# A change to a kernel

A Trainium2 kernel in raw Bass. Each change is traced through the code before it is run; then its result is given, and at the end why.

## The kernel

This version passes the check below. Parts that the changes do not touch are left out, as marked.

~~~python
from contextlib import ExitStack
import numpy as np
import concourse.bass as bass
from concourse import mybir
F32 = mybir.dt.float32
U8 = mybir.dt.uint8
I32 = mybir.dt.int32
ALU = mybir.AluOpType
ACT = mybir.ActivationFunctionType
AX = mybir.AxisListType.X
P = 128
B, S = 128, 64
T = B * S
# ... lines 14 to 17 left out
class Scope:
# ... lines 19 to 24 left out
    def sb(self, name, shape, dt=F32):
        return self.ctx.enter_context(self.nc.sbuf_tensor(f"{self.name}_{name}", shape, dt))
    def sbs(self, name, shape, dt=F32):
        return [self.sb(f"{name}{u}", shape, dt) for u in range(self.flights)]
    def psum(self, name):
        return [self.ctx.enter_context(self.nc.psum_tensor(f"{self.name}_{name}{u}", [P, 8 // self.flights, BANK],
                                                           F32)) for u in range(self.flights)]
    def sem(self, name):
        self.semaphores.append(self.nc.alloc_semaphore(f"{self.name}_{name}"))
        return self.semaphores[-1]
# ... lines 35 to 48 left out
    def __init__(self, s, name, width, k, mean, var, eps, after=None):
# ... lines 50 to 95 left out
    for _, _, step, at in sorted(steps, key=lambda s: s[:2]):
# ... lines 97 to 106 left out
def staggered(turns, period, *steps):
    for _, j, m in sorted((m * period + place, j, m) for j, (place, _) in enumerate(steps) for m in range(turns)):
        steps[j][1](m)
def interleaved(*groups):
    order = sorted((start + (m - first) * period + place, g, j, m) for g, (first, turns, start, period, steps) in enumerate(groups)
                   for j, (place, _) in enumerate(steps) for m in range(first, first + turns))
    for _, g, j, m in order:
        groups[g][4][j][1](m)
# ... lines 115 to 142 left out
def mha(nc, k, name, cross, w, col, scale, at, out_mult=1.0, has_wo=True, add_q=False, bias=None,
        rowmask=None, centred=True, arriving=None, early=None, ahead=(), in_place=False):
    CT = 256
    NB, NT = CT // S, T // CT
    with ExitStack() as ctx:
# ... lines 148 to 162 left out
        ps = ctx.enter_context(nc.psum_tensor(f"{name}_ps", [P, 8, BANK], F32))
        loaded, bias_loaded, zeroed, w_steps, weights, bk_ready, bo_mm, bo_ready = (s.sem(x) for x in (
            "loaded", "bias_loaded", "zeroed", "w_steps", "weights", "bk_ready", "bo_mm", "bo_ready"))
# ... lines 166 to 172 left out
        block = ctx.enter_context(nc.Block())
        xres, cols = k["x"], k["cols"]
        src = k["ctx"] if cross else xres
        PERIOD, place = at
# ... lines 177 to 272 left out
        def _(pe):
# ... lines 274 to 289 left out
            def values(t):
# ... lines 291 to 444 left out
                    dve.tensor_tensor(wx[:], W[3][:], k["center"][:], ALU.add).then_inc(weights, 1)
# ... lines 446 to 517 left out
def wide_mha(nc, k, name, cross, w, col, scale, at, out_mult=1.0, has_wo=True, add_q=False, bias=None,
        rowmask=None, centred=True, arriving=None, early=None, ahead=(), by_dve=()):
    CT = 256
    NB, NT = CT // S, T // CT
    with ExitStack() as ctx:
# ... lines 523 to 537 left out
        ps = ctx.enter_context(nc.psum_tensor(f"{name}_ps", [P, 8, BANK], F32))
        loaded, bias_loaded, zeroed, w_steps, weights, bk_ready, bo_mm, bo_ready = (s.sem(x) for x in (
            "loaded", "bias_loaded", "zeroed", "w_steps", "weights", "bk_ready", "bo_mm", "bo_ready"))
# ... lines 541 to 548 left out
        block = ctx.enter_context(nc.Block())
        xres, cols = k["x"], k["cols"]
        src = k["ctx"] if cross else xres
        PERIOD, place = at
# ... lines 553 to 806 left out
                    dve.tensor_tensor(wx[:], W[3][:], k["center"][:], ALU.add).then_inc(weights, 1)
# ... lines 808 to 871 left out
def quantised_ffn(nc, k, early):
    CT, NS, HT = 512, 4, 4
    NT, CLOSE_AFTER = T // CT, 5
    with ExitStack() as ctx:
# ... lines 876 to 886 left out
        ps = ctx.enter_context(nc.psum_tensor("L0_ffn_ps", [P, 8, BANK], F32))
        round_set, w_abs, w_total, w_steps, w_ready = (s.sem(x) for x in (
            "round_set", "w_abs", "w_total", "w_steps", "w_ready"))
# ... lines 890 to 895 left out
        block = ctx.enter_context(nc.Block())
        xres, ident = k["x"], k["ident"]
# ... lines 898 to 915 left out
        def _(pool):
            def hidden_back(half):
                def step(t):
                    u = t % 2
                    pool.wait_ge(aq_half[half], t + 1)
                    for j in (2 * half, 2 * half + 1):
                        m = pool.tensor_scalar(aq[u][:, j, :], aq[u][:, j, :], ROUND, qinv[u][:, 1, j:j + 1],
                                               ALU.subtract, ALU.mult)
                    m.then_inc(aq_ready[half], 1)
                return step
            staggered(NT, 14.4, (33.5, hidden_back(0)), (35.7, hidden_back(1)))
        @block.tensor
        def _(pe):
# ... lines 929 to 980 left out
            def contract(t):
                pe.wait_ge(aT_ready[0], t + 1)
                pe.wait_ge(aT_ready[1], t + 1)
                if t >= 1:
                    pe.wait_ge(var_ready, t)
                if t >= CLOSE_AFTER + 1:
                    pe.wait_ge(closed, t - CLOSE_AFTER)
                for a in range(HT):
                    m = pe.matmul(ps[:, 7, :], w2[:, a, :], aT[t % 2][:, a, :], start=(a == 0), stop=(a == HT - 1))
                m.then_inc(y_mm, 1)
# ... lines 991 to 1010 left out
        def _(act):
# ... lines 1012 to 1018 left out
            def quantise_tokens(t):
# ... lines 1020 to 1023 left out
                for j in range(NS):
                    m = act.activation(xq[u][:, j, :], ps[:, 6, j * P:(j + 1) * P], ACT.Identity, bias=half_round[:],
                                       scale=qs[u][:, 0, j:j + 1])
# ... lines 1027 to 1173 left out
def linear_attention(nc, k, early, col):
    CT, NS = 512, 4
    NB, NT = CT // S, T // CT
    with ExitStack() as ctx:
# ... lines 1178 to 1183 left out
        kv, at = s.sbs("kv", [P, 2, NS, P]), s.sbs("at", [P, CT])
        ra, sa, h, rb, sb = (s.sbs(n, [P, CT]) for n in ("ra", "sa", "h", "rb", "sb"))
        ps = ctx.enter_context(nc.psum_tensor("L1_attn_ps", [P, 8, BANK], F32))
        w_steps, w_ready, c_mm, c_ready = (s.sem(n) for n in ("w_steps", "w_ready", "c_mm", "c_ready"))
# ... lines 1188 to 1195 left out
        block = ctx.enter_context(nc.Block())
        xres, ident, cols = k["x"], k["ident"], k["cols"]
# ... lines 1198 to 1202 left out
        def _(pool):
            def scale_keys(t):
                pool.wait_ge(ks_ready, t + 1)
                pool.tensor_tensor(fk[t % 2][:], fk[t % 2][:], ks[t % 2][:], ALU.mult).then_inc(k_ready, 1)
            staggered(NT, 10.5, (0.0, scale_keys))
        @block.tensor
        def _(pe):
# ... lines 1210 to 1212 left out
            def keys(t):
# ... lines 1214 to 1220 left out
            def values(t):
# ... lines 1222 to 1340 left out
            dve.tensor_scalar(turned[:], k["center"][:], cc("gamma"), None, ALU.mult).then_inc(w_ready, 1)
# ... lines 1342 to 1404 left out
def routed_experts(nc, k, d, name, early, ahead=()):
    gated = name == "L1_ffn"
    NE, NT, RING = 8, T // P, 8
    SLOTS = 2 * NT + NE
    TURNS = SLOTS // RING
    F = d[name + "_up"].shape[2]
    FT = -(-F // P)
    rows = [min(P, F - P * a) for a in range(FT)]
    UP = 2 * F if gated else F
    CT, NQ, QT = 4 * P, T // (4 * P), 4
    xrows = nc.dram_tensor(name + "_xrows", (T, P), F32, kind="Internal").ap()
    yrows = nc.dram_tensor(name + "_yrows", ((2 * NT + SLOTS) * P, P), F32, kind="Internal").ap()
    with ExitStack() as ctx:
# ... lines 1418 to 1424 left out
        iota, ticket, before, total_of, resets, dump, rank = (
# ... lines 1426 to 1449 left out
        ps = s.psum("ps")
# ... lines 1451 to 1462 left out
        half_sum, weighed, mixed, xc_mm, sq_ready, var_mm, ln_ready, rs_ready, closed = (s.sem(x) for x in (
            "half_sum", "weighed", "mixed", "xc_mm", "sq_ready", "var_mm", "ln_ready", "rs_ready", "closed"))
        block = ctx.enter_context(nc.Block())
        xres, ident = k["x"], k["ident"]
# ... lines 1467 to 1495 left out
        def _(pool):
            pool.wait_ge(table, 2)
            for v in range(4):
                pool.wait_ge(row_stored[v], 16 * len(parts3[v::4]))
            def gather(t):
                if t >= RING:
                    pool.wait_ge(x_mm, t - RING + 1)
                pool.indirect_dma_start(xg[t % RING][:], None, xrows,
                                        bass.IndirectOffsetOnAxis(ap=take[:, t:t + 1], axis=0)) \
                    .then_inc(gathered[t % RING], 16)
            def scatter(t):
                pool.wait_ge(y_ready, t + 2)
                pool.indirect_dma_start(yrows, bass.IndirectOffsetOnAxis(ap=put[:, t:t + 1], axis=0),
                                        yo[t % RING][:], None).then_inc(scattered[t % RING], 16)
            staggered(SLOTS, 1, (0, gather), (8.5, scatter))
        @block.tensor
        def _(pe):
# ... lines 1513 to 1520 left out
            for c, hot in enumerate((hot1, hot2)):
                pe.wait_ge(hot_ready, c + 1)
                flat = hot[:].rearrange("p e j -> p (e j)")
# ... lines 1524 to 1533 left out
            def tokens(t):
                pe.wait_ge(gathered[t % RING], 16 * (t // RING + 1))
                pe.wait_ge(xT_ready, t + 1)
                pe.transpose(ps[0][:, 3, 0:P], xg[t % RING][:], ident[:]).then_inc(x_mm, 1)
# ... lines 1538 to 1551 left out
            def contract(t):
                u = t % 2
                at = pe.value_load(bias_at[0:1, t:t + 1], min_val=0, max_val=(NE - 1) * P)
                if t == 0:
                    pe.wait_ge(centered, 1)
                pe.wait_ge(mT_ready[u], t // 2 + 1)
                pe.wait_ge(y_ready, t + 1)
                for a in range(FT):
                    g = pe.matmul(ps[1][:, 3, 0:P], mT[u][0:rows[a], a * P:(a + 1) * P],
                                  down[a][:, bass.ds(at, P)], start=(a == 0), stop=(a == FT - 1))
                g.then_inc(y_mm, 1)
# ... lines 1563 to 1668 left out
        def _(dve):
# ... lines 1670 to 1805 left out
            def mix(q):
# ... lines 1807 to 1818 left out
                z.then_inc(mixed, 1)
            def close(q):
                dve.wait_ge(rs_ready, q + 1)
                dve.tensor_tensor(xres[:, q * CT:(q + 1) * CT], ps[q // 2 % 2][:, q % 2, :], rs[q % 3], ALU.mult) \
                    .then_inc(closed, 1)
            staggered(NQ, 2.7, (0, mix), (8.0, close))
def rwkv(nc, k, d, ahead=()):
    NL, CT = 4, 512
    NT, NB, S1, FT = T // CT, CT // S, S + 1, 4
    TURNS, PERIOD = NL * NT, 17.9
    END, END_PERIOD = TURNS * PERIOD + -1.0, 7.184657726639579
    LOW, GAP, RANGE = -1e38, 40.0, -40.0
    with ExitStack() as ctx:
# ... lines 1832 to 1838 stand in the diff
                                  s.sb("cold", [P, NL, 2]))
        rate, decay = s.sb("rate", [P, NL]), s.sb("decay", [P, NL, NB, S])
        wo_mean, lnf, endw = s.sb("wo_mean", [P, NL]), s.sb("lnf", [P, 1]), s.sb("endw", [P, P])
        sqa, rsa, sqb, rsb = (s.sb(x, [P, CT]) for x in ("sqa", "rsa", "sqb", "rsb"))
# ... lines 1843 to 1853 stand in the diff
        ab_arg, ab_ready, g_raw, g_arg, g_ready, bv_ready, den_ready, num_ready, gv_ready, top, low, low_r = (
            s.sem(x) for x in ("ab_arg", "ab_ready", "g_raw", "g_arg", "g_ready", "bv_ready", "den_ready", "num_ready",
# ... lines 1856 to 1872 stand in the diff
            return t.rearrange("p b t -> p (b t)")
        @block.sync
        def _(sp):
            wkvro, cols = d["L2_attn_wkvro"], d["L2_attn_col"]
            sp.dma_start(col[:], cols.rearrange("l p j -> p l j")).then_inc(col_loaded, 16)
            sp.dma_start(lnf[:], d["L2_attn_lnf"]).then_inc(col_loaded, 16)
# ... lines 1879 to 1885 stand in the diff
            for stage in ahead:
# ... lines 1887 to 1896 stand in the diff
                    pe.wait_ge(ln1, m)
                pe.matmul(ps[:, 0, :], avg[:], sqa[:], start=True, stop=True).then_inc(var1_mm, 1)
            def mixed_in(bank, j, l):
                pe.matmul(ps[:, bank, :], now[:, 3 * l + j, :], hp1[:, :, 1:S1], start=True, stop=False)
                return pe.matmul(ps[:, bank, :], old[:, 3 * l + j, :], hp1[:, :, 0:S], start=False, stop=True)
            def keys(m):
                pe.wait_ge(h1, m + 1)
                if m % NT == 0:
                    pe.wait_ge(ready, m // NT + 1)
                    pe.wait_ge(w_loaded[m // NT], 16 * LOADS)
# ... lines 1907 to 1910 left out
            def values(m):
                pe.wait_ge(h1, m + 1)
# ... lines 1913 to 1916 left out
            def receptance(m):
                pe.wait_ge(rmixed, m + 1)
                if m:
                    pe.wait_ge(rc, m)
                pe.matmul(ps[:, 4, :], now[:, 3 * at(m)[0] + 2, :], rmix[:], start=True, stop=True).then_inc(r_mm, 1)
            def output(m):
                pe.wait_ge(wkv, m + 1)
                if m:
                    pe.wait_ge(ln2, m)
                pe.matmul(ps[:, 1, :], wo[:, at(m)[0], :], gv[:], start=True, stop=True).then_inc(o_mm, 1)
            def variance2(m):
                pe.wait_ge(sq2, m + 1)
                pe.matmul(ps[:, 1, :], avg[:], sqb[:], start=True, stop=True).then_inc(var2_mm, 1)
            def hidden(m, half):
                pe.wait_ge(mixed, m + 1)
                if half:
                    pe.wait_ge(relu, 2 * m + 1)
                elif m:
                    pe.wait_ge(xc3, m)
                for a in (2 * half, 2 * half + 1):
                    r = pe.matmul(ps[:, 5 + a % 2, :], wck[:, at(m)[0], a * P:(a + 1) * P], mix[:], start=True, stop=True)
# ... lines 1938 to 1950 stand in the diff
                    r = pe.matmul(ps[:, 7, :], wcv[:, at(m)[0], a, :], rl[:, a, :], start=(a == 0), stop=(a == FT - 1))
                r.then_inc(vv_mm, 1)
            def centred(m):
                pe.wait_ge(z, m + 1)
                pe.matmul(ps[:, 5, :], center[:], er2[:], start=True, stop=True).then_inc(z_mm, 1)
            def end_sum(m):
                e = m - TURNS
                bank = 2 + e % 2
                pe.wait_ge(h1, m + 1)
                if e == 0:
                    pe.wait_ge(ab_arg, TURNS)
                    pe.wait_ge(g_raw, TURNS)
                elif e == 1:
                    pe.wait_ge(bv_ready, TURNS)
                    pe.wait_ge(gv_ready, TURNS)
                else:
                    pe.wait_ge(eclosed, e - 1)
                pe.matmul(ps[:, bank, :], center[:], xres[:, e * CT:(e + 1) * CT], start=True, stop=False)
                pe.matmul(ps[:, bank, :], endw[:], hp1[:, :, 1:S1], start=False, stop=True).then_inc(er_mm, 1)
            def end_variance2(m):
                e = m - TURNS
                pe.wait_ge(esq2, e + 1)
                if e:
                    pe.wait_ge(eln2, e)
# ... lines 1975 to 2003 stand in the diff
                    act.wait_ge(h1, m)
                act.activation(rsa[:], ps[:, 0, :], ACT.Ln, bias=eps).then_inc(ln1, 1)
                act.wait_ge(ln1, m + 1)
                act.activation(rsa[:], rsa[:], ACT.Exp, scale=-0.5).then_inc(rs1, 1)
            def half_mixed_r(m):
                l = at(m)[0]
                act.wait_ge(h1, m + 1)
                if m % NT == 0:
                    act.wait_ge(ready, m // NT + 1)
                if m:
                    act.wait_ge(r_mm, m)
                act.activation(flat(rmix[:]), hp1[:, :, 1:S1], ACT.Identity, scale=tnow[:, l, 2:3]).then_inc(half_rmix, 1)
            def exp_r(m):
                act.wait_ge(rc, m + 1)
                act.activation(er[:], er[:], ACT.Exp, scale=-1.0).then_inc(er_exp, 1)
            def ln_r(m):
                act.wait_ge(er_exp, m + 1)
                act.activation(er[:], er[:], ACT.Ln, bias=1.0).then_inc(er_ready, 1)
            def exp_ab(m):
# ... lines 2023 to 2025 left out
            def exp_g(m):
                act.wait_ge(g_arg, m + 1)
                act.activation(ex[:, 0, :, 1:S], ex[:, 0, :, 1:S], ACT.Exp).then_inc(g_ready, 1)
            def ln_denominator(m):
                act.wait_ge(low, m + 1)
                if m:
                    act.wait_ge(wkv, m)
                act.activation(tokens(dl[:]), dn[:], ACT.Ln).then_inc(ln_low, 1)
            def reciprocal(m):
                act.wait_ge(low_r, m + 1)
                act.activation(tokens(dl[:]), tokens(dl[:]), ACT.Exp, scale=-1.0).then_inc(rec, 1)
            def square2(m):
                act.wait_ge(xc2, m + 1)
                if m:
                    act.wait_ge(var2_mm, m)
                act.activation(sqb[:], xw[:, at(m)[1]], ACT.Square).then_inc(sq2, 1)
            def rstd2(m):
                act.wait_ge(var2_mm, m + 1)
                if m:
                    act.wait_ge(h2, m)
                act.activation(rsb[:], ps[:, 1, :], ACT.Ln, bias=eps).then_inc(ln2, 1)
                act.wait_ge(ln2, m + 1)
                act.activation(rsb[:], rsb[:], ACT.Exp, scale=-0.5).then_inc(rs2, 1)
            def half_mixed(m):
                l = at(m)[0]
                act.wait_ge(h2, m + 1)
# ... lines 2052 to 2065 stand in the diff
            def ln_rr(m):
                act.wait_ge(er2_exp, m + 1)
                act.activation(er2[:], er2[:], ACT.Ln, bias=1.0).then_inc(er2_ln, 1)
            def sigmoid_rr(m):
                act.wait_ge(er2_ln, m + 1)
                act.activation(er2[:], er2[:], ACT.Exp, scale=-1.0).then_inc(er2_ready, 1)
            def end_square2(m):
                e = m - TURNS
# ... lines 2074 to 2076 left out
                else:
                    act.wait_ge(r_mm, TURNS)
                act.activation(rmix[:], ps[:, 2 + e % 2, :], ACT.Square).then_inc(esq2, 1)
            def end_rstd2(m):
                e = m - TURNS
                act.wait_ge(evar2, e + 1)
                if e:
                    act.wait_ge(eclosed, e)
                else:
                    act.wait_ge(ab_arg, TURNS)
                    act.wait_ge(g_raw, TURNS)
# ... lines 2088 to 2102 stand in the diff
                dve.memset(t[:, :, 0:1], 0.0)
            for j, first_token in enumerate((1.0, 0.0, 1.0)):
                dve.memset(ex[:, j, :, 0:1], first_token)
            dve.memset(flat(dn[:])[:, :, 0:1], 1.0)
            dve.memset(decay[:], 0.0).then_inc(w_steps, 1)
            steps = [1]
            def then(instruction):
                steps[0] += 1
# ... lines 2111 to 2115 left out
            dve.wait_ge(rate_exp, 1)
            dve.wait_ge(col_loaded, 32)
            then(dve.tensor_scalar(rate[:], rate[:], -1.0, None, ALU.mult))
            then(dve.tensor_tensor(tnow[:], col[:, :, 1:4], each(col[:, :, 0:1], [P, NL, 3]), ALU.mult))
            then(dve.tensor_tensor(told[:], each(col[:, :, 0:1], [P, NL, 3]), tnow[:], ALU.subtract))
            then(dve.tensor_tensor(cnow[:], col[:, :, 7:9], each(col[:, :, 6:7], [P, NL, 2]), ALU.mult))
            then(dve.tensor_tensor(cold[:], each(col[:, :, 6:7], [P, NL, 2]), cnow[:], ALU.subtract))
            then(dve.tensor_scalar(endw[:], center[:], lnf[:, 0:1], None, ALU.mult))
            for l in range(NL):
                then(dve.tensor_scalar(decay[:, l, :, :], decay[:, l, :, :], rate[:, l:l + 1], None, ALU.add))
            then(dve.memset(decay[:, :, :, 0:1].rearrange("p l b o -> p (l b) o"), LOW))
            def prepare(l):
                dve.wait_ge(w_loaded[l], 16 * LOADS)
# ... lines 2129 to 2136 stand in the diff
                dve.sem_inc(ready, 1)
            prepare(0)
            def normal1(m):
                dve.wait_ge(rs1, m + 1)
                if m > TURNS:
                    dve.wait_ge(er_mm, m - TURNS)
                elif m:
# ... lines 2144 to 2150 stand in the diff
                dve.scalar_tensor_tensor(flat(rmix[:]), hp1[:, :, 0:S], told[:, l, 2:3], flat(rmix[:]), ALU.mult, ALU.add) \
                    .then_inc(rmixed, 1)
            def clamp_r(m):
                dve.wait_ge(r_mm, m + 1)
                if m:
                    dve.wait_ge(low_r, m)
                dve.tensor_scalar(er[:], ps[:, 4, :], RANGE, None, ALU.max).then_inc(rc, 1)
            def running_max(m):
# ... lines 2159 to 2162 left out
                dve.tensor_tensor_scan(tokens(mm[:]), tokens(decay[:, at(m)[0], :, :]), ps[:, 2, :], LOW, ALU.add, ALU.max) \
                    .then_inc(mx, 1)
            def exponents_ab(m):
                l = at(m)[0]
                dve.wait_ge(mx, m + 1)
                if m:
                    dve.wait_ge(num_ready, m)
                    dve.wait_ge(den_ready, m)
                dve.scalar_tensor_tensor(ex[:, 1, :, 1:S], mm[:, :, 0:S - 1], rate[:, l:l + 1], mm[:, :, 1:S], ALU.add, ALU.subtract)
                dve.tensor_tensor(ex[:, 2, :, 1:S], flat(ps[:, 2, :])[:, :, 1:S], mm[:, :, 1:S], ALU.subtract).then_inc(ab_arg, 1)
            def exponent_g(m):
# ... lines 2174 to 2180 left out
            def clamp_g(m):
                dve.wait_ge(g_raw, m + 1)
                dve.tensor_scalar(ex[:, 0, :, 1:S], ex[:, 0, :, 1:S], GAP, None, ALU.min).then_inc(g_arg, 1)
            def weighted(m):
# ... lines 2185 to 2189 left out
            def scan_den(m):
                dve.wait_ge(ab_ready, m + 1)
                if m:
                    dve.wait_ge(low, m)
                dve.tensor_tensor_scan(tokens(den[:]), tokens(ex[:, 1, :, :]), tokens(ex[:, 2, :, :]), 0.0, ALU.mult, ALU.add) \
                    .then_inc(den_ready, 1)
            def scan_num(m):
                dve.wait_ge(bv_ready, m + 1)
                if m:
                    dve.wait_ge(top, m)
                dve.tensor_tensor_scan(tokens(num[:]), tokens(ex[:, 1, :, :]), tokens(bv[:]), 0.0, ALU.mult, ALU.add) \
                    .then_inc(num_ready, 1)
            def bonus(m):
                dve.wait_ge(g_ready, m + 1)
                dve.wait_ge(v_mm, m + 1)
                if m:
                    dve.wait_ge(o_mm, m)
                dve.tensor_tensor(flat(gv[:]), ex[:, 0, :, :], flat(ps[:, 3, :]), ALU.mult).then_inc(gv_ready, 1)
            def numerator(m):
# ... lines 2209 to 2241 stand in the diff
                    dve.wait_ge(z_mm, m)
                dve.tensor_scalar(er2[:], ps[:, 7, :], -40.0, None, ALU.max).then_inc(rrc, 1)
            def gated(m):
                dve.wait_ge(er2_ready, m + 1)
                dve.wait_ge(vv_mm, 2 * m + 2)
                dve.tensor_tensor(er2[:], er2[:], ps[:, 7, :], ALU.mult).then_inc(z, 1)
            def residual2(m):
                dve.wait_ge(z_mm, m + 1)
                dve.tensor_tensor(xw[:, at(m)[1]], xw[:, at(m)[1]], ps[:, 5, :], ALU.add).then_inc(xc3, 1)
            def end_close(m):
                e = m - TURNS
                dve.wait_ge(ers2, e + 1)
# ... lines 2254 to 2266 stand in the diff
    SCALE = float(P) ** -0.5
    with ExitStack() as ctx:
        s = Scope(nc, ctx, "L2_xattn")
        W, w_mean, bo = early.tile["w"], s.sb("w_mean", [P, 1]), s.sb("bo", [P, 1])
        length, lengthf = early.tile["length"], s.sb("lengthf", [P, S])
        iota_q, iota_k = early.tile["iota_q"], early.tile["iota_k"]
        qm = s.sb("qm", [P, S])
        masks, E, PT = s.sbs("masks", [P, NP, S]), s.sbs("E", [P, NP, S]), s.sbs("PT", [P, 2, P])
        ct = [s.sb(f"ct{v}", [P, 2, 2, P]) for v in range(RING)]
        mx, z, rz = s.sbs("mx", [P, NP]), s.sbs("z", [P, NP]), s.sbs("rz", [P, NP])
        at, sq, rs = s.sbs("at", [P, CT]), s.sbs("sq", [P, CT]), s.sbs("rs", [P, CT])
        ps = ctx.enter_context(nc.psum_tensor("L2_xattn_ps", [P, 8, BANK], F32))
        w_steps, weights, b_mm, b_ready, mask_steps = (s.sem(x) for x in (
            "w_steps", "weights", "b_mm", "b_ready", "mask_steps"))
# ... lines 2281 to 2287 left out
        block = ctx.enter_context(nc.Block())
        xres, cres, ident, cols = k["x"], k["ctx"], k["ident"], k["cols"]
        tokens = d["ctx_tokens"]
# ... lines 2291 to 2293 left out
        def _(sp):
            for stage in ahead:
                stage.load(sp)
            for t in range(NT):
                if t >= RING:
                    sp.wait_ge(o_mm, t - RING + 1)
                for j in range(2):
                    for half in range(2):
                        b = t * NB + 4 * j + 2 * half
                        sp.dma_start(ct[t % RING][64 * half:64 * half + 64, j, :, :],
                                     tokens[b:b + 2].rearrange("b k f -> k b f")).then_inc(ct_loaded[t % RING], 16)
        @block.gpsimd
        def _(pool):
            def weigh(t):
                u = t % 2
                pool.wait_ge(rz_ready, t + 1)
                pool.tensor_tensor(E[u][:], E[u][:], rz[u][:].rearrange("p (a o) -> p a o", o=1).to_broadcast([P, NP, S]),
                                   ALU.mult).then_inc(p_ready, 1)
            staggered(NT, 4.4, (9.7, weigh))
# ... lines 2313 to 2454 left out
def joint_attention(nc, k, early, col):
    CT, NB, HP, DJ = 256, 4, 4, 64
    INNER = 2 * HP * DJ
    NT = T // CT
    with ExitStack() as ctx:
        s = Scope(nc, ctx, "L3_xattn")
        wq, wk1, wk2, wv1, wv2, wo = (early.tile[n] for n in ("wq", "wk1", "wk2", "wv1", "wv2", "wo"))
# ... lines 2462 to 2468 left out
        ps = ctx.enter_context(nc.psum_tensor("L3_xattn_ps", [P, 8, BANK], F32))
# ... lines 2470 to 2478 left out
        block = ctx.enter_context(nc.Block())
        xres, cres, ident, cols = k["x"], k["ctx"], k["ident"], k["cols"]
# ... lines 2481 to 2501 left out
        def flat(banks):
            return banks.rearrange("p a c -> p (a c)")
        @block.gpsimd
        def _(pool):
            def normalise(j):
                def step(t):
                    u = t % 2
                    pool.wait_ge(rz_ready[j], t + 1)
                    pool.tensor_tensor(E[u][:, j], E[u][:, j],
                                       rz[u][:, j].rearrange("p (a o) -> p a o", o=1).to_broadcast([P, 8, P]),
                                       ALU.mult).then_inc(norm_ready[j], 1)
                return step
            staggered(NT, 16.6, (26.8, normalise(0)), (40.8, normalise(1)))
        @block.tensor
        def _(pe):
# ... lines 2517 to 2525 left out
            def values(j, sem):
# ... lines 2527 to 2726 left out
def slot_experts(nc, k, d, col, out, stored):
    CT, NP, NS, NE, FT = 512, 4, 16, 16, 4
    NB, NT, HELD = CT // S, T // CT, 8
    SCALE = DH ** -0.5
    cols, xres, ident = k["cols"], k["x"], k["ident"]
# ... lines 2732 to 2753 left out
def slot_gather(nc, k, d, cc, x_of, slots, load_expert, ecol, ecol_loaded):
    CT, NP, NS = 512, 4, 16
    NB, NT, HELD = CT // S, T // CT, 8
    SCALE = DH ** -0.5
    xres, ident = k["x"], k["ident"]
    with ExitStack() as ctx:
# ... lines 2760 to 2769 left out
        D, half = s.sbs("D", [P, NB, 8, NS]), s.sbs("half", [P, NB, 4, NS])
        ps = ctx.enter_context(nc.psum_tensor("L3_gather_ps", [P, 8, BANK], F32))
# ... lines 2772 to 2776 left out
        block = ctx.enter_context(nc.Block())
        @block.sync
        def _(sp):
            for tile, n in zip(W, "qkvo"):
                sp.dma_start(tile[:], d["L3_ffn_d_W" + n]).then_inc(loaded, 16)
            sp.dma_start(slotT[:], d["L3_ffn_slotT"]).then_inc(loaded, 16)
            sp.dma_start(rows[:], d["const_head_rows"]).then_inc(loaded, 16)
            sp.dma_start(diag[:], d["const_half_rows"]).then_inc(loaded, 16)
            sp.dma_start(ecol[:], d["L3_ffn_ecol"].rearrange("e p j -> p e j")).then_inc(ecol_loaded, 16)
            for e in range(HELD):
                load_expert(sp, e)
        @block.gpsimd
        def _(pool):
            def weigh(t):
                u = t % 2
                pool.wait_ge(rz_ready, t + 1)
                e3 = E[u][:].rearrange("p t b k -> p (t b) k")
                pool.tensor_tensor(e3, e3, rz[u][:].rearrange("p (a o) -> p a o", o=1).to_broadcast([P, 2 * NB, S]), ALU.mult) \
                    .then_inc(p_ready, 1)
            def add_halves(t):
                u = t % 2
                pool.wait_ge(d_ready, t + 1)
                if t >= 2:
                    pool.wait_ge(y_mm, t - 1)
                pool.tensor_tensor(half[u][:], D[u][:, :, 0:4, :], D[u][:, :, 4:8, :], ALU.add).then_inc(half_ready, 1)
            staggered(NT, 7.0, (11.2, weigh), (25.2, add_halves))
        @block.tensor
        def _(pe):
# ... lines 2805 to 2821 left out
            def values(t):
# ... lines 2823 to 2860 left out
        def _(act):
            act.preload_act_table(ACT.Exp)
            def copy_values(t):
                act.wait_ge(v_mm, t + 1)
                if t >= 2:
                    act.wait_ge(o_mm, t - 1)
                act.activation(Vt[t % 2][:].rearrange("p a c -> p (a c)"), ps[:, 6, :], ACT.Copy).then_inc(v_ready, 1)
            def exponentials(t):
                act.wait_ge(sub_ready, t + 1)
                for j in range(2):
                    m = act.activation(E[t % 2][:, j], E[t % 2][:, j], ACT.Exp, bias=shift[:, j, 0:1])
                m.then_inc(exp_ready, 1)
            def copy_turned(t):
                act.wait_ge(t_mm, t + 1)
                if t >= 2:
                    act.wait_ge(o_mm, t - 1)
                act.activation(PT[t % 2][:].rearrange("p j b c -> p j (b c)"), ps[:, 2:4, :], ACT.Copy).then_inc(pt_ready, 1)
            staggered(NT, 7.0, (6.0, copy_values), (0.0, exponentials), (11.4, copy_turned))
# ... lines 2879 to 2935 left out
def slot_mlps(nc, k, slots, load_expert, w, w_loaded, ecol, ecol_loaded, ahead):
    NS, NE, FT, HELD, NQ = 16, 16, 4, 8, 4
    w1, wg, w2 = w
    with ExitStack() as ctx:
# ... lines 2940 to 2943 left out
        ps = ctx.enter_context(nc.psum_tensor("L3_mlps_ps", [P, 8, BANK], F32))
# ... lines 2945 to 2948 left out
        block = ctx.enter_context(nc.Block())
        flat = slots[:].rearrange("p s b -> p (s b)")
        h_flat = hn[:].rearrange("p s b -> p (s b)")
        @block.sync
        def _(sp):
            ahead.load(sp)
            for e in range(HELD, NE):
                sp.wait_ge(y_mm, e - HELD + 1)
                load_expert(sp, e)
        @block.tensor
        def _(pe):
# ... lines 2960 to 2976 left out
            def contract(e):
                pe.wait_ge(m_ready, e + 1)
                if e >= 2:
                    pe.wait_ge(closed, e - 1)
                for a in range(FT):
                    r = pe.matmul(ps[:, 4 + e % 2, 0:B], w2[e % HELD][:, a, :], m[e % 2][:, a * B:(a + 1) * B],
                                  start=(a == 0), stop=(a == FT - 1))
                r.then_inc(y_mm, 1)
# ... lines 2985 to 3010 left out
        def _(dve):
# ... lines 3012 to 3015 left out
            def scale(e):
# ... lines 3017 to 3033 left out
def slot_combine(nc, k, early, cc, x_of, slots, out, stored):
    CT, NP, NS = 512, 4, 16
    NB, NT = CT // S, T // CT
# ... lines 3037 to 3048 left out
        at, sq, rs = s.sbs("at", [P, CT]), s.sbs("sq", [P, CT]), s.sbs("rs", [P, CT])
        ps = ctx.enter_context(nc.psum_tensor("L3_combine_ps", [P, 8, BANK], F32))
        w_steps, weights, b_mm, b_ready, k2_mm, v2_mm, k2_ready, v2_ready = (s.sem(x) for x in (
            "w_steps", "weights", "b_mm", "b_ready", "k2_mm", "v2_mm", "k2_ready", "v2_ready"))
# ... lines 3053 to 3058 left out
        block = ctx.enter_context(nc.Block())
        @block.sync
        def _(sp):
            for q in range(OUT_PIECES):
                c = slice(q * T // OUT_PIECES, (q + 1) * T // OUT_PIECES)
                sp.wait_ge(closed, (q + 1) * NT // OUT_PIECES)
                sp.dma_start(out[:, c], k["x"][:, c]).then_inc(stored, 16)
            sp.wait_ge(stored, 16 * OUT_PIECES)
# ... lines 3067 to 3254 left out
def program(nc, d, col, out):
    with ExitStack() as ctx:
# ... lines 3257 to 3267 left out
            def _(sp):
                for n in FIRST:
                    sp.dma_start(k[n][:], d["const_" + n]).then_inc(first, 16)
                sp.dma_start(k["cols"][:], d["cols"]).then_inc(first, 16)
                sp.wait_ge(first, 16 * (len(FIRST) + 1))
# ... lines 3273 to 3281 left out
        with ExitStack() as front:
# ... lines 3283 to 3290 left out
            gated = Early(nc, front, "L1_ffn_early", **expert_weights("L1_ffn", d["L1_ffn_up"].shape[2]))
# ... lines 3292 to 3304 left out
        with ExitStack() as middle:
# ... lines 3306 to 3314 left out
            joint = Early(nc, middle, "L3_xattn_early",
                          wo=([P, 4, P], F32, d["L3_xattn_Wo"].rearrange("(a p) o -> p a o", p=P)),
# ... lines 3317 to 3422 left out
~~~

## The check

Each version is built for the chip and then run in the instruction-level simulator with its race detector on. The run must end, and the outputs must be finite and agree with the reference within bounds. A version can fail by a data race, a semaphore race, a deadlock, NaN or inf, wrong values, a read of memory that it has not written, or a refusal by the build. The simulator fills memory that was never written with NaN and refuses most reads of bytes that still belong to an earlier tile.

## Change 1, to the kernel above

~~~diff
--- before.py
+++ after.py
@@ -1832,7 +1832,7 @@
         s = Scope(nc, ctx, "L2_attn", flights=1)
         xw = s.sb("xw", [P, T])
         now, old = s.sb("now", [P, NL * 3, P]), s.sb("old", [P, NL * 3, P])
-        rnow, rold = s.sb("rnow", [P, NL, P]), s.sb("rold", [P, NL, P])
+        rnow = s.sb("rnow", [P, NL, P])
         wo, wck, wcv = s.sb("wo", [P, NL, P]), s.sb("wck", [P, NL, FT * P]), s.sb("wcv", [P, NL, FT, P])
         col = s.sb("col", [P, NL, 9])
         tnow, told, cnow, cold = (s.sb("tnow", [P, NL, 3]), s.sb("told", [P, NL, 3]), s.sb("cnow", [P, NL, 2]),
@@ -1843,11 +1843,10 @@
         hp1, hp2 = s.sb("hp1", [P, NB, S1]), s.sb("hp2", [P, NB, S1])
         mm, num, den, dl = (s.sb(x, [P, NB, S]) for x in ("mm", "num", "den", "dl"))
         ex, bv = s.sb("ex", [P, 3, NB, S]), s.sb("bv", [P, NB, S])
-        gv, dn, er, er2, mix, rmix = (s.sb(x, [P, CT]) for x in ("gv", "dn", "er", "er2", "mix", "rmix"))
+        gv, dn, er, er2, mix, rmix, rmix2 = (s.sb(x, [P, CT]) for x in ("gv", "dn", "er", "er2", "mix", "rmix", "rmix2"))
         rl = s.sb("rl", [P, FT, CT])
         ps = s.psum("ps")[0]
-        col_loaded, w_steps, rate_exp, ready, c_mm, entered = (s.sem(x) for x in (
-            "col_loaded", "w_steps", "rate_exp", "ready", "c_mm", "entered"))
+        col_loaded, w_steps, rate_exp, ready = (s.sem(x) for x in ("col_loaded", "w_steps", "rate_exp", "ready"))
         w_loaded = [s.sem(f"w_loaded{l}") for l in range(NL)]
         sq1, var1_mm, ln1, rs1, h1, k_mm, v_mm, r_mm, rc, er_exp, er_ready, mx = (s.sem(x) for x in (
             "sq1", "var1_mm", "ln1", "rs1", "h1", "k_mm", "v_mm", "r_mm", "rc", "er_exp", "er_ready", "mx"))
@@ -1856,17 +1855,20 @@
                                "gv_ready", "top", "low", "low_r"))
         ln_low, rec, wkv, o_mm, xc2, sq2, var2_mm, ln2, rs2, h2, half_mix, mixed = (s.sem(x) for x in (
             "ln_low", "rec", "wkv", "o_mm", "xc2", "sq2", "var2_mm", "ln2", "rs2", "h2", "half_mix", "mixed"))
-        half_rmix, rmixed = s.sem("half_rmix"), s.sem("rmixed")
-        kka_mm, kkb_mm, rr_mm, relu, sr, vv_mm, rrc, er2_exp, er2_ln, er2_ready, z, z_mm, xc3 = (s.sem(x) for x in (
-            "kka_mm", "kkb_mm", "rr_mm", "relu", "sr", "vv_mm", "rrc", "er2_exp", "er2_ln", "er2_ready", "z", "z_mm",
-            "xc3"))
+        half_rmix, rmixed, half_rmix2, rmixed2 = (s.sem(x) for x in ("half_rmix", "rmixed", "half_rmix2", "rmixed2"))
+        kka_mm, kkb_mm, rr_mm, relu, sra, srb, vv_mm, rrc, er2_exp, er2_ln, er2_ready, z, z_mm, xc3 = (s.sem(x) for x in (
+            "kka_mm", "kkb_mm", "rr_mm", "relu", "sra", "srb", "vv_mm", "rrc", "er2_exp", "er2_ln", "er2_ready", "z",
+            "z_mm", "xc3"))
         er_mm, esq2, evar2, eln2, ers2, eclosed = (s.sem(x) for x in ("er_mm", "esq2", "evar2", "eln2", "ers2", "eclosed"))
         block = ctx.enter_context(nc.Block())
         xres, center, avg, eps = k["x"], k["center"], k["avg"], k["eps5"]
-        LOADS = 7
+        LOADS = 6
         def at(m):
             l, n = divmod(m, NT)
             return l, slice(n * CT, (n + 1) * CT)
+        def before(m):
+            l, tokens_of = at(m)
+            return (xres if l == 0 else xw)[:, tokens_of]
         def flat(t):
             return t.rearrange("p (b t) -> p b t", t=S)
         def tokens(t):
@@ -1879,7 +1881,7 @@
             for l in range(NL):
                 for half in (now, old):
                     sp.dma_start(half[:, 3 * l:3 * l + 3, :], wkvro[l, :, 0:3, :]).then_inc(w_loaded[l], 16)
-                for tile, j in ((wo, 3), (rnow, 4), (rold, 4)):
+                for tile, j in ((wo, 3), (rnow, 4)):
                     sp.dma_start(tile[:, l, :], wkvro[l, :, j, :]).then_inc(w_loaded[l], 16)
                 sp.dma_start(wck[:, l, :], d["L2_attn_wck"][l]).then_inc(w_loaded[l], 16)
                 sp.dma_start(wcv[:, l, :, :], d["L2_attn_wcv"][l].rearrange("(a p) o -> p a o", p=P)).then_inc(w_loaded[l], 16)
@@ -1887,10 +1889,6 @@
                 stage.load(sp)
         @block.tensor
         def _(pe):
-            def enter(m):
-                if m:
-                    pe.wait_ge(ln1, m)
-                pe.matmul(ps[:, 0, :], center[:], xres[:, m * CT:(m + 1) * CT], start=True, stop=True).then_inc(c_mm, 1)
             def variance1(m):
                 pe.wait_ge(sq1, m + 1)
                 if m:
@@ -1938,13 +1936,12 @@
                 r.then_inc((kka_mm, kkb_mm)[half], 1)
             def receptance2(m):
                 l = at(m)[0]
-                pe.wait_ge(h2, m + 1)
+                pe.wait_ge(rmixed2, m + 1)
                 if m:
                     pe.wait_ge(z, m)
-                pe.matmul(ps[:, 7, :], rnow[:, l, :], hp2[:, :, 1:S1], start=True, stop=False)
-                pe.matmul(ps[:, 7, :], rold[:, l, :], hp2[:, :, 0:S], start=False, stop=True).then_inc(rr_mm, 1)
+                pe.matmul(ps[:, 7, :], rnow[:, l, :], rmix2[:], start=True, stop=True).then_inc(rr_mm, 1)
             def contract(m, half):
-                pe.wait_ge(sr, 2 * m + 1 + half)
+                pe.wait_ge((sra, srb)[half], m + 1)
                 if not half:
                     pe.wait_ge(rrc, m + 1)
                 for a in (2 * half, 2 * half + 1):
@@ -1975,29 +1972,23 @@
                 else:
                     pe.wait_ge(rc, TURNS)
                 pe.matmul(ps[:, 4, :], avg[:], rmix[:], start=True, stop=True).then_inc(evar2, 1)
-            interleaved((0, NT, 0, PERIOD, ((0.0, enter),)),
-                        (0, TURNS, 0, PERIOD, (
-                            (10.1, variance1), (20.6, keys), (25.6, values), (24.1, receptance), (44.6, output),
-                            (52.6, variance2), (59.8, lambda m: hidden(m, 0)), (58.7, receptance2),
-                            (63.5, lambda m: hidden(m, 1)), (70.3, lambda m: contract(m, 0)),
-                            (70.8, lambda m: contract(m, 1)), (76.1, centred))),
-                        (TURNS, NT, END, END_PERIOD, ((3.2, variance1), (16.2, end_sum), (21.2, end_variance2))))
+            interleaved((0, TURNS, 0, PERIOD, (
+                            (6.8, variance1), (20.0, keys), (27.3, values), (32.9, receptance), (46.1, output),
+                            (52.9, variance2), (61.4, lambda m: hidden(m, 0)), (61.0, receptance2),
+                            (66.5, lambda m: hidden(m, 1)), (71.2, lambda m: contract(m, 0)),
+                            (72.1, lambda m: contract(m, 1)), (76.8, centred))),
+                        (TURNS, NT, END, END_PERIOD, ((6.3, variance1), (18.9, end_sum), (22.1, end_variance2))))
         @block.scalar
         def _(act):
             act.preload_act_table_set("natural_log_exp_and_others")
             act.wait_ge(col_loaded, 32)
             act.activation(rate[:], col[:, :, 4], ACT.Exp).then_inc(rate_exp, 1)
-            def copy_entered(m):
-                act.wait_ge(c_mm, m + 1)
-                act.activation(xw[:, m * CT:(m + 1) * CT], ps[:, 0, :], ACT.Copy).then_inc(entered, 1)
             def square1(m):
-                if m < NT:
-                    act.wait_ge(entered, m + 1)
-                else:
+                if m >= NT:
                     act.wait_ge(xc3, m - NT + 1)
                 if m:
                     act.wait_ge(var1_mm, m)
-                act.activation(sqa[:], xw[:, at(m)[1]], ACT.Square).then_inc(sq1, 1)
+                act.activation(sqa[:], before(m), ACT.Square).then_inc(sq1, 1)
             def rstd1(m):
                 act.wait_ge(var1_mm, m + 1)
                 if m:
@@ -2052,14 +2043,20 @@
                 if m:
                     act.wait_ge(kkb_mm, m)
                 act.activation(flat(mix[:]), hp2[:, :, 1:S1], ACT.Identity, scale=cnow[:, l, 0:1]).then_inc(half_mix, 1)
+            def half_mixed_r2(m):
+                l = at(m)[0]
+                act.wait_ge(h2, m + 1)
+                if m:
+                    act.wait_ge(rr_mm, m)
+                act.activation(flat(rmix2[:]), hp2[:, :, 1:S1], ACT.Identity, scale=cnow[:, l, 1:2]).then_inc(half_rmix2, 1)
             def rectified(m, half):
                 act.wait_ge((kka_mm, kkb_mm)[half], m + 1)
                 if m:
                     act.wait_ge(vv_mm, 2 * m - 1 + half)
                 act.activation(rl[:, 2 * half:2 * half + 2, :], ps[:, 5:7, :], ACT.Relu).then_inc(relu, 1)
-            def squared(m, half):
-                act.wait_ge(relu, 2 * m + 1 + half)
-                act.activation(rl[:, 2 * half:2 * half + 2, :], rl[:, 2 * half:2 * half + 2, :], ACT.Square).then_inc(sr, 1)
+            def squared(m):
+                act.wait_ge(relu, 2 * m + 1)
+                act.activation(rl[:, 0:2, :], rl[:, 0:2, :], ACT.Square).then_inc(sra, 1)
             def exp_rr(m):
                 act.wait_ge(rrc, m + 1)
                 act.activation(er2[:], er2[:], ACT.Exp, scale=-1.0).then_inc(er2_exp, 1)
@@ -2088,15 +2085,37 @@
                 act.activation(tokens(mm[:]), ps[:, 4, :], ACT.Ln, bias=eps).then_inc(eln2, 1)
                 act.wait_ge(eln2, e + 1)
                 act.activation(tokens(mm[:]), tokens(mm[:]), ACT.Exp, scale=-0.5).then_inc(ers2, 1)
-            interleaved((0, NT, 0, PERIOD, ((4.2, copy_entered),)),
-                        (0, TURNS, 0, PERIOD, (
-                            (5.4, square1), (20.8, half_mixed_r), (16.8, rstd1), (28.1, exp_r), (36.8, ln_r),
-                            (38.5, ln_denominator), (31.6, exp_ab), (30.3, exp_g), (41.1, reciprocal),
-                            (50.5, square2), (53.2, rstd2), (57.8, half_mixed),
-                            (62.7, lambda m: rectified(m, 0)), (63.4, lambda m: squared(m, 0)),
-                            (67.5, lambda m: rectified(m, 1)), (69.9, lambda m: squared(m, 1)),
-                            (61.6, exp_rr), (62.1, ln_rr), (63.9, sigmoid_rr))),
-                        (TURNS, NT, END, END_PERIOD, ((0.0, square1), (6.8, rstd1), (17.5, end_square2), (24.4, end_rstd2))))
+            interleaved((0, TURNS, 0, PERIOD, (
+                            (-9.1, square1), (13.3, half_mixed_r), (-0.9, rstd1), (28.8, exp_r), (30.9, ln_r),
+                            (28.3, ln_denominator), (19.4, exp_ab), (23.8, exp_g), (34.0, reciprocal),
+                            (38.7, square2), (45.3, rstd2), (48.7, half_mixed), (48.0, half_mixed_r2), (54.9, lambda m: rectified(m, 0)), (55.1, squared),
+                            (60.1, lambda m: rectified(m, 1)),
+                            (61.0, exp_rr), (64.2, ln_rr), (64.5, sigmoid_rr))),
+                        (TURNS, NT, END, END_PERIOD, ((-5.2, square1), (1.7, rstd1), (12.7, end_square2), (17.8, end_rstd2))))
+        @block.gpsimd
+        def _(pool):
+            def denominator(m):
+                pool.wait_ge(g_ready, m + 1)
+                pool.wait_ge(den_ready, m + 1)
+                if m:
+                    pool.wait_ge(ln_low, m)
+                pool.tensor_tensor(flat(dn[:])[:, :, 1:S], ex[:, 0, :, 1:S], den[:, :, 0:S - 1], ALU.add).then_inc(low, 1)
+            def denominator_r(m):
+                pool.wait_ge(ln_low, m + 1)
+                pool.wait_ge(er_ready, m + 1)
+                pool.tensor_tensor(tokens(dl[:]), er[:], tokens(dl[:]), ALU.add).then_inc(low_r, 1)
+            def quotient(m):
+                pool.wait_ge(rec, m + 1)
+                pool.wait_ge(top, m + 1)
+                pool.tensor_tensor(gv[:], gv[:], tokens(dl[:]), ALU.mult).then_inc(wkv, 1)
+            def normal2(m):
+                pool.wait_ge(rs2, m + 1)
+                if m:
+                    pool.wait_ge(mixed, m)
+                    pool.wait_ge(rmixed2, m)
+                pool.tensor_tensor(hp2[:, :, 1:S1], flat(xw[:, at(m)[1]]), flat(rsb[:]), ALU.mult).then_inc(h2, 1)
+            pool.wait_ge(w_steps, 1)
+            staggered(TURNS, PERIOD, (39.9, denominator), (48.8, denominator_r), (50.0, quotient), (58.1, normal2))
         @block.vector
         def _(dve):
             for t in (hp1, hp2):
@@ -2129,8 +2148,6 @@
                 for w, c in ((now, tnow), (old, told)):
                     kv = w[:, 3 * l:3 * l + 2, :]
                     dve.tensor_tensor(kv, kv, each(c[:, l, 0:2].rearrange("p (j o) -> p j o", o=1), [P, 2, P]), ALU.mult)
-                for w, c in ((rnow, cnow), (rold, cold)):
-                    dve.tensor_scalar(w[:, l, :], w[:, l, :], c[:, l, 1:2], None, ALU.mult)
                 then(dve.tensor_reduce(wo_mean[:, l:l + 1], wo[:, l, :], AX, ALU.add))
                 then(dve.tensor_scalar(wo_mean[:, l:l + 1], wo_mean[:, l:l + 1], 1.0 / P, None, ALU.mult))
                 then(dve.tensor_scalar(wo[:, l, :], wo[:, l, :], wo_mean[:, l:l + 1], None, ALU.subtract))
@@ -2144,7 +2161,7 @@
                     dve.wait_ge(k_mm, m)
                     dve.wait_ge(v_mm, m)
                     dve.wait_ge(rmixed, m)
-                dve.tensor_tensor(hp1[:, :, 1:S1], flat(xw[:, at(m)[1]]), flat(rsa[:]), ALU.mult).then_inc(h1, 1)
+                dve.tensor_tensor(hp1[:, :, 1:S1], flat(before(m)), flat(rsa[:]), ALU.mult).then_inc(h1, 1)
             def mix_r(m):
                 l = at(m)[0]
                 dve.wait_ge(half_rmix, m + 1)
@@ -2209,33 +2226,22 @@
                 dve.wait_ge(gv_ready, m + 1)
                 dve.wait_ge(num_ready, m + 1)
                 dve.tensor_tensor(flat(gv[:])[:, :, 1:S], flat(gv[:])[:, :, 1:S], num[:, :, 0:S - 1], ALU.add).then_inc(top, 1)
-            def denominator(m):
-                dve.wait_ge(g_ready, m + 1)
-                dve.wait_ge(den_ready, m + 1)
-                if m:
-                    dve.wait_ge(ln_low, m)
-                dve.tensor_tensor(flat(dn[:])[:, :, 1:S], ex[:, 0, :, 1:S], den[:, :, 0:S - 1], ALU.add).then_inc(low, 1)
-            def denominator_r(m):
-                dve.wait_ge(ln_low, m + 1)
-                dve.wait_ge(er_ready, m + 1)
-                dve.tensor_tensor(tokens(dl[:]), er[:], tokens(dl[:]), ALU.add).then_inc(low_r, 1)
-            def quotient(m):
-                dve.wait_ge(rec, m + 1)
-                dve.wait_ge(top, m + 1)
-                dve.tensor_tensor(gv[:], gv[:], tokens(dl[:]), ALU.mult).then_inc(wkv, 1)
             def residual1(m):
                 dve.wait_ge(o_mm, m + 1)
-                dve.tensor_tensor(xw[:, at(m)[1]], xw[:, at(m)[1]], ps[:, 1, :], ALU.add).then_inc(xc2, 1)
-            def normal2(m):
-                dve.wait_ge(rs2, m + 1)
-                if m:
-                    dve.wait_ge(rr_mm, m)
-                dve.tensor_tensor(hp2[:, :, 1:S1], flat(xw[:, at(m)[1]]), flat(rsb[:]), ALU.mult).then_inc(h2, 1)
+                dve.tensor_tensor(xw[:, at(m)[1]], before(m), ps[:, 1, :], ALU.add).then_inc(xc2, 1)
             def mix_k(m):
                 l = at(m)[0]
                 dve.wait_ge(half_mix, m + 1)
                 dve.scalar_tensor_tensor(flat(mix[:]), hp2[:, :, 0:S], cold[:, l, 0:1], flat(mix[:]), ALU.mult, ALU.add) \
                     .then_inc(mixed, 1)
+            def mix_r2(m):
+                l = at(m)[0]
+                dve.wait_ge(half_rmix2, m + 1)
+                dve.scalar_tensor_tensor(flat(rmix2[:]), hp2[:, :, 0:S], cold[:, l, 1:2], flat(rmix2[:]), ALU.mult, ALU.add) \
+                    .then_inc(rmixed2, 1)
+            def squared(m):
+                dve.wait_ge(relu, 2 * m + 2)
+                dve.tensor_tensor(rl[:, 2:4, :], rl[:, 2:4, :], rl[:, 2:4, :], ALU.mult).then_inc(srb, 1)
             def clamp_rr(m):
                 dve.wait_ge(rr_mm, m + 1)
                 if m:
@@ -2254,13 +2260,13 @@
                 dve.wait_ge(er_mm, e + 1)
                 dve.tensor_tensor(xres[:, e * CT:(e + 1) * CT], ps[:, 2 + e % 2, :], tokens(mm[:]), ALU.mult).then_inc(eclosed, 1)
             interleaved((0, TURNS, 0, PERIOD, (
-                            (21.3, normal1), (30.4, mix_r), (32.3, clamp_r), (31.0, running_max), (34.3, exponents_ab),
-                            (31.9, exponent_g), (32.7, clamp_g), (37.0, weighted), (37.7, scan_den), (38.2, scan_num),
-                            (34.9, bonus), (40.0, numerator), (39.1, denominator), (42.8, denominator_r),
-                            (49.4, quotient), (52.7, residual1), (60.2, normal2), (62.6, mix_k), (66.0, clamp_rr),
-                            (75.9, gated), (80.3, residual2))),
-                        (1, NL - 1, PERIOD, PERIOD, ((21.3, prepare),)),
-                        (TURNS, NT, END, END_PERIOD, ((15.8, normal1), (33.6, end_close))))
+                            (14.8, normal1), (22.4, mix_r), (32.4, clamp_r), (25.1, running_max), (25.5, exponents_ab),
+                            (25.7, exponent_g), (27.3, clamp_g), (32.5, weighted), (30.7, scan_den), (35.1, scan_num),
+                            (36.7, bonus), (40.6, numerator), (44.9, residual1), (55.1, mix_k), (54.7, mix_r2), (68.0, squared),
+                            (61.4, clamp_rr),
+                            (72.4, gated), (74.0, residual2))),
+                        (1, NL - 1, PERIOD, PERIOD, ((-2.6, prepare),)),
+                        (TURNS, NT, END, END_PERIOD, ((10.3, normal1), (27.2, end_close))))
 def padded_attention(nc, k, d, col, early, ahead):
     CT = 512
     NB, NP, NT, RING = CT // S, CT // P, T // CT, 4
~~~

### Trace

1. Hunks in order.
- Allocation: `rold` goes (4·128·4 = 2048 B per partition) and `rmix2` comes (512·4 = 2048 B).
- Semaphores: `c_mm`, `entered` go. `half_rmix2`, `rmixed2` come. `sr` becomes `sra`, `srb`.
- `LOADS` 7→6, new `before(m)`, one DMA fewer per layer.
- PE: `enter` goes, `receptance2` is one matmul on `rmix2` in bank 7, `contract` waits `sra`/`srb`, places change.
- ACT: `copy_entered` goes, `square1` reads `before(m)`, `half_mixed_r2` comes, `squared` covers `rl[:, 0:2]` only.
- New gpsimd block: `denominator`, `denominator_r`, `quotient`, `normal2`.
- DVE: those four leave, receptance weights are no longer scaled, `mix_r2` and `squared` come, `normal1` and `residual1` read `before(m)`, and the places change.

2. Do the loads add up? Per layer: `now`, `old`, `wo`, `rnow`, `wck`, `wcv` = 6, hence 96. `keys` at m = 0, 16, 32, 48 waits `16 * LOADS`. That covers `rnow` before `receptance2`, with no DVE scaling left to await. Space grows by nothing, and semaphores by one.

3. Is the receptance algebra kept? Old: W·diag(cnow) on the current token plus W·diag(cold) on the previous one, both copies from `wkvro[l, :, 4, :]`. New: `rmix2` = cnow·h + cold·h_prev with the same column `1:2`, then `rnow`. It is equal. The single matmul has start and stop both true, so nothing accumulates on stale bits.

4. Does layer 0 need `center @ xres`? The preceding expert stage closes with `xres = ps * rs`, beside semaphores `xc_mm`, `var_mm`, `rs_ready`. The matmul filling that bank is left out. The printed names indicate a centred sum scaled per token with no later gain or offset. Its mean is then zero and centring repeats nothing useful.

`before(m)` for m = 0..15 gives `xres`, for m = 16 gives `xw` slice 0, and for m = 64 (l = 4) `xw` again. `xw` is first written by `residual1(0..15)`. Its first readers are `square2`, behind `xc2`, and `normal2`, behind `rs2`. `square1(16)` waits `xc3` ≥ 1. Nothing reads `xw` unwritten, and `xres` is overwritten only in `end_close`.

5. `hp2` is now written by GpSimd. Readers in turn m-1 are the two ACT halves and `mix_k`, `mix_r2`. `normal2(m)` waits `mixed` ≥ m and `rmixed2` ≥ m, and each follows its ACT half. All four are covered. Column 0 is set by the DVE memsets, and `pool.wait_ge(w_steps, 1)` orders these too. For reads, `rs2` ≥ m+1 implies `xc2` ≥ m+1 through `sq2` and `var2_mm`. `rsb` is reused only after `h2` ≥ m.

6. `rmix2`: ACT writes after `rr_mm` ≥ m, DVE after `half_rmix2` ≥ m+1, PE reads after `rmixed2` ≥ m+1. `cnow` is ready: ACT waited `ready` ≥ 1 in `half_mixed_r(0)` (13.3, ahead of 48.0).

7. `dn`, `dl`, `den`, `gv`, `er` across engines. `dn`: the pool waits `ln_low` ≥ m. `den`: `scan_den` waits `low` ≥ m. `er`: `clamp_r` waits `low_r` ≥ m. `dl`: `ln_denominator` waits `wkv` ≥ m. `gv`: `bonus` waits `o_mm` ≥ m, which follows `wkv`.

What about `ex[:, 0]`, read by pool `denominator(m-1)` and overwritten by `exponent_g(m)`? The waits of `exponent_g` are among the left-out lines. The printed waits queued before it (`num_ready`, `den_ready`, `mx`) do not imply `low` ≥ m, so this ordering cannot be confirmed. The printed neighbours do write such waits out even where both sides were DVE (`low` in `scan_den`, `top` in `scan_num`). It stays the open place.

8. `rl`: ACT squares 0:2 after `relu` ≥ 2m+1, DVE squares 2:4 after 2m+2. `contract(m,1)` waits `srb`. `rectified(m,1)` waits `vv_mm` ≥ 2m, so the DVE write and its matmul are over. Banks 5 and 6: `hidden(m,0)` waits `xc3` ≥ m, which follows `z`, `vv_mm`, `srb`, `relu`. Bank 7: `z` ≥ m before, `rrc` before contract.

9. Operand legality: the pool touches only SBUF (`ex`, `den`, `dn`, `er`, `dl`, `gv`, `xw`, `rsb`, `hp2`), as the PSUM page of the Trainium skill requires. No pool op reads partitions that a different core wrote, since all are elementwise on equal partitions. Each new DVE op starts both SBUF inputs at partition 0.

10. Could the new places deadlock? Seek a common time per step: DVE as written, PE −3, ACT +6.3, pool −8.6. Then, in time order:
- `square1` −2.8, `variance1` 3.8, `rstd1` 5.4, `normal1` 14.8, `keys` 17.0, `half_mixed_r` 19.6, `mix_r` 22.4, `values` 24.3, `running_max` 25.1, `exponents_ab` 25.5, `exp_ab` 25.7, `clamp_g` 27.3, `receptance` 29.9, `exp_g` 30.1.
- `scan_den` 30.7, `denominator` 31.3, `clamp_r` 32.4, `ln_denominator` 34.6, `exp_r` 35.1, `ln_r` 37.2, `denominator_r` 40.2, `reciprocal` 40.3, `numerator` 40.6, `quotient` 41.4, `output` 43.1, `residual1` 44.9, `square2` 45.0, `variance2` 49.9, `rstd2` 51.6.

`normal2` comes to 49.5, before 51.6. Is that a cycle? On the pool it lies between `denominator(m+1)` (49.2) and `denominator_r(m+1)` (58.1), so it may move to 53 without changing its queue. Then `half_mixed_r2` 54.3, `mix_r2` 54.7, `half_mixed` 55.0, `mix_k` 55.1 follow.

11. Second half: `receptance2` 58.0, `hidden0` 58.4, `rectified0` 61.2, `clamp_rr` 61.4, `hidden1` 63.5, `rectified1` 66.4, `exp_rr` 67.3, DVE `squared` 68.0, `contract` 68.2 and 69.1, `sigmoid_rr` 70.8, `gated` 72.4, `centred` 73.8, `residual2` 74.0. Every printed edge goes forward.

Cross-turn edges, with 17.9 added: `hidden(m,0)` 76.3 after `xc3` 74.0; `normal1` 32.7 after `v_mm` 24.3; `output` 61.0 after `ln2` 51.6; `values` 42.2 after `gv_ready` 36.7; `rstd1` 23.3 after `h1` 14.8. `prepare(1..3)` at 15.3, 33.2, 51.1 waits only for DMA and for its own steps on DVE.

12. Tail, relative to turn 64: `square1` 0.1, `variance1` 2.3, `rstd1` 7.0, `normal1` 9.3, `end_sum` 14.9, `end_square2` 18.0, `end_variance2` 18.1, `end_rstd2` 23.1, `end_close` 26.2. `end_sum(1)` 22.1 follows `gv_ready(63)` 18.8. `end_sum(2)` 29.3 follows `end_close(0)` 26.2. `normal1(1)` 16.5 follows `end_sum(0)` 14.9. The last, `square1(79)` at 107.9, needs `residual2(63)` at 56.1. It is acyclic.

13. Each of `low`, `low_r`, `wkv`, `h2` has one incrementing engine, the pool. `sra` and `srb` have one each, and splitting `sr` avoids mixed increments.

14. Weighing: no printed line fails. The riskiest new access is pool `denominator` reading `ex[:, 0]` against the next `exponent_g`, whose waits are unseen. Next is the dropped centring. The moved write of `hp2` is closed by `pool.wait_ge(rmixed2, m)` with `pool.wait_ge(mixed, m)`. The forecast is a pass, with a data race on `ex` as the chief alternative.

Verdict before the run: it passes the check (chance of passing: 83 in 100).

### Result

The version passed the check. It also gave the right result on a Trainium2 chip.

## Why change 1 passed

A near version deadlocked:

~~~text
DeadlockException: Deadlock detected!
simulate(): machine quiescent with 20 timeline(s) still parked — deadlock:
  Core 0: DVE waits for ACT, ACT waits for DVE.
  Core 0: DVE is stuck at I-40101 (TensorTensor, kernel.py:2244): L2_attn_relu (Sem162) is 1 and must be >= 2. ACT I-35561 (Activation, kernel.py:2056) would add 1, but comes 1 instruction after I-35559, where ACT is stuck; 126 more instructions would add to it.
  Core 0: ACT is stuck at I-35559 (Activation, kernel.py:2016): L2_attn_ab_arg (Sem131) is 2 and must be >= 3. DVE I-40106 (TensorTensor, kernel.py:2189) would add 1, but comes 3 instructions after I-40101, where DVE is stuck; 61 more instructions would add to it.
[cut]
~~~

From that version to this one (the hunks that bear on the fault; 2 others are left out):

~~~diff
--- before.py
+++ after.py
@@ -2087,10 +2087,10 @@
                 act.activation(tokens(mm[:]), tokens(mm[:]), ACT.Exp, scale=-0.5).then_inc(ers2, 1)
             interleaved((0, TURNS, 0, PERIOD, (
-                            (5.4, square1), (20.8, half_mixed_r), (16.8, rstd1), (28.1, exp_r), (36.8, ln_r),
-                            (38.5, ln_denominator), (31.6, exp_ab), (30.3, exp_g), (41.1, reciprocal),
-                            (50.5, square2), (53.2, rstd2), (57.8, half_mixed), (57.9, half_mixed_r2), (62.7, lambda m: rectified(m, 0)), (63.4, squared),
-                            (67.5, lambda m: rectified(m, 1)),
-                            (61.6, exp_rr), (62.1, ln_rr), (63.9, sigmoid_rr))),
-                        (TURNS, NT, END, END_PERIOD, ((0.0, square1), (6.8, rstd1), (17.5, end_square2), (24.4, end_rstd2))))
+                            (-9.1, square1), (13.3, half_mixed_r), (-0.9, rstd1), (28.8, exp_r), (30.9, ln_r),
+                            (28.3, ln_denominator), (19.4, exp_ab), (23.8, exp_g), (34.0, reciprocal),
+                            (38.7, square2), (45.3, rstd2), (48.7, half_mixed), (48.0, half_mixed_r2), (54.9, lambda m: rectified(m, 0)), (55.1, squared),
+                            (60.1, lambda m: rectified(m, 1)),
+                            (61.0, exp_rr), (64.2, ln_rr), (64.5, sigmoid_rr))),
+                        (TURNS, NT, END, END_PERIOD, ((-5.2, square1), (1.7, rstd1), (12.7, end_square2), (17.8, end_rstd2))))
         @block.gpsimd
         def _(pool):
@@ -2261,11 +2261,11 @@
                 dve.tensor_tensor(xres[:, e * CT:(e + 1) * CT], ps[:, 2 + e % 2, :], tokens(mm[:]), ALU.mult).then_inc(eclosed, 1)
             interleaved((0, TURNS, 0, PERIOD, (
-                            (21.3, normal1), (30.4, mix_r), (32.3, clamp_r), (31.0, running_max), (34.3, exponents_ab),
-                            (31.9, exponent_g), (32.7, clamp_g), (37.0, weighted), (37.7, scan_den), (38.2, scan_num),
-                            (34.9, bonus), (40.0, numerator), (52.7, residual1), (62.6, mix_k), (62.7, mix_r2), (69.9, squared),
-                            (66.0, clamp_rr),
-                            (75.9, gated), (80.3, residual2))),
-                        (1, NL - 1, PERIOD, PERIOD, ((21.3, prepare),)),
-                        (TURNS, NT, END, END_PERIOD, ((15.8, normal1), (33.6, end_close))))
+                            (14.8, normal1), (22.4, mix_r), (32.4, clamp_r), (25.1, running_max), (25.5, exponents_ab),
+                            (25.7, exponent_g), (27.3, clamp_g), (32.5, weighted), (30.7, scan_den), (35.1, scan_num),
+                            (36.7, bonus), (40.6, numerator), (44.9, residual1), (55.1, mix_k), (54.7, mix_r2), (68.0, squared),
+                            (61.4, clamp_rr),
+                            (72.4, gated), (74.0, residual2))),
+                        (1, NL - 1, PERIOD, PERIOD, ((-2.6, prepare),)),
+                        (TURNS, NT, END, END_PERIOD, ((10.3, normal1), (27.2, end_close))))
 def padded_attention(nc, k, d, col, early, ahead):
     CT = 512
~~~

The new ordering risk is `squared` on DVE. It waits `relu` ≥ 2m+2, raised by ACT `rectified(m, 1)`, so besides its earlier waits for ACT, DVE now also waits for `rectified(m, 1)`, ahead of which ACT waits for a later turn of DVE.

The near version shows the cycle.
- On DVE, `squared(0)` at 69.9 stood ahead of `exponents_ab(2)` at 34.3 + 35.8 = 70.1.
- On ACT, `exp_ab(2)` at 31.6 + 35.8 = 67.4 stood ahead of `rectified(0, 1)` at 67.5.
- DVE I-40101 therefore waited for `relu` 2 from I-35561. That was behind I-35559, which waited for `ab_arg` 3 from I-40106, behind I-40101.

In this version ACT keeps its order: `exp_ab(2)` 19.4 + 35.8 = 55.2, `rectified(0, 1)` 60.1. The DVE places `(25.5, exponents_ab)` and `(68.0, squared)` put `exponents_ab(2)` at 61.3, ahead of `squared(0)`, so `ab_arg` reaches 3 first. Every turn has the same offsets.

The deciding rule is that instructions of one queue issue in the order in which `interleaved` sorts them, so the waits must point forward in one common time. The sort is in the code, strict FIFO for ACT and DVE in the Trainium skill ("TensorE: Matmul & The Clock Gate"), and the blocked pair in the message.

The trace in hindsight. The forecast was right. Steps 10 and 11 decided it: one time scale gives `exponents_ab(2)` 61.3, `exp_ab(2)` 61.5, `rectified(0, 1)` 66.4, `squared(0)` 68.0, though the trace never singled out this chain.

Step 7 is false: "this ordering cannot be confirmed". `mix_r(m)` (22.4) precedes `exponent_g(m)` (25.7) on DVE and waits `half_rmix` ≥ m+1. On ACT, `ln_denominator(m-1)` at 28.3 − 17.9 = 10.4 precedes `half_mixed_r(m)` at 13.3 and waits `low` ≥ m. Step 14 repeats that doubt as "chief alternative".

Step 4 rested on names and left-out lines; the right values settle the dropped centring for the tested inputs.

To carry over. When work moves to another engine in a kernel whose queues are sorted by place numbers, compare the new wait, across neighbouring turns, with the waits ahead of its incrementer. Here `squared(m)` had to come after `exponents_ab(m+2)`, because `exp_ab(m+2)` precedes `rectified(m, 1)`.
